# A change to a kernel

A Trainium2 kernel in raw Bass. Each change is traced through the code before it is run; then its result is given, and at the end why.

## The inputs

The reference program's inputs, by name, type and shape:

~~~text
x: float32 [4096, 256]
adj: bool [4096, 4096]
L0_gnn_masked_x: float32 [4096, 256]
L0_gnn_Wlq: float32 [256, 256]
L0_gnn_Wlk: float32 [256, 256]
L0_gnn_Wlv: float32 [256, 256]
L0_gnn_blv: float32 [256]
L0_gnn_Wgq: float32 [256, 256]
L0_gnn_Wgk: float32 [256, 256]
L0_gnn_Wgv: float32 [256, 256]
L0_gnn_bgv: float32 [256]
L0_gnn_Wes: float32 [256, 1]
L0_gnn_Wev: float32 [256, 256]
L0_gnn_bev: float32 [256]
L0_ffn_ln_g: float32 [256]
L0_ffn_ln_b: float32 [256]
L0_ffn_attn_w: float32 [256, 256]
L0_ffn_attn_b: float32 [256]
L0_ffn_gate_w: float32 [8, 256]
L0_ffn_fc1_w: float32 [8, 1024, 256]
L0_ffn_fc1_b: float32 [8, 1024]
L0_ffn_fc2_w: float32 [8, 256, 1024]
L0_ffn_fc2_b: float32 [8, 256]
L0_ffn_next_w: float32 [256, 256]
L0_ffn_next_b: float32 [256]
~~~

## The kernel

This version passes the check below. Parts that the changes do not touch are left out, as marked.

~~~python
import concourse.bass as bass
from concourse import mybir
from contextlib import ExitStack
fp32 = mybir.dt.float32
fp32r = mybir.dt.float32r
uint8 = mybir.dt.uint8
ALU = mybir.AluOpType
ACT = mybir.ActivationFunctionType
AX = mybir.AxisListType
N, D, E, HID = 4096, 256, 8, 1024
P = 128
KD = D // P
NT = N // P
CH = 512
TG = CH // P
NG = N // CH
# ... lines 17 to 23 stand in the diff
KT = NT
TILES = BLOCKS * KT
LEAD = 5
LAG = KT + LEAD
SLOTS = 37
AHEAD = 2
LASTS = KT - 1
VRING = 3
LATE = 7
PAIRS = TILES // 2
def wait(engine, semaphore, value):
    if isinstance(value, int) and value <= 0:
        return
    engine.wait_ge(semaphore, value)
def split_product(nc, out, lhs, rhs, start=True, stop=True):
    pairs = [(lh, rh, k, len(lhs)) for k, (lh, rh) in enumerate(zip(lhs, rhs))]
    for (l_hi, l_lo), (r_hi, r_lo), k, n in pairs:
        nc.tensor.matmul(out, l_hi, r_hi, start=start and k == 0, stop=False)
        nc.tensor.matmul(out, l_hi, r_lo, start=False, stop=False)
        last = nc.tensor.matmul(out, l_lo, r_hi, start=False, stop=stop and k == n - 1)
    return last
def gnn_moe_kernel(nc, x, mx, mxT, adj, wlqT, wlkT, wgkT, wgqT, wgv, bgv, wes, wlv, blv, wev, bev,
# ... lines 46 to 57 left out
    with ctx:
        def sb(name, shape, dt=fp32):
            return ctx.enter_context(nc.sbuf_tensor(name, shape, dt))
# ... lines 61 to 65 left out
        def region(start, end):
            position = [start]
            def place(name, shape, dt=fp32):
                buffer = nc.alloc_sbuf_tensor_at(name, shape, dt, offset=position[0])
# ... lines 70 to 76 left out
        def sem(name):
            return ctx.enter_context(nc.semaphore(name))
        settled = {}
        def settle(engine):
            if engine.engine not in settled:
                settled[engine.engine] = sem(f"settled_{len(settled)}")
# ... lines 83 to 87 left out
        ident = sb("ident", [P, P])
        wes_b = sb("wes_b", [P, D])
        wg_b = sb("wg_b", [P, D])
        lnT_at = nc.sbuf_base
        lnT_hi = sb("lnT_hi", [P, KD, N], fp32r)
        lnT_lo = sb("lnT_lo", [P, KD, N], fp32r)
        slots_at = nc.sbuf_base
        SLOT = CH * 4
        rings_at = slots_at + SLOTS * SLOT
        scores = nc.alloc_sbuf_tensor_at("scores", [P, SLOTS, CH], fp32, offset=slots_at)
        rings = region(rings_at, nc.sbuf_usable_end)
        qw_hi = rings("qw_hi", [P, KD, D], fp32r)
        qw_lo = rings("qw_lo", [P, KD, D], fp32r)
        q_at = rings_at + 2 * SLOT
        q_lo = rings("q_lo", [P, 2, KD, CH], fp32r)
# ... lines 103 to 108 stand in the diff
        flow_at = q_at + 8 * SLOT + 4 * CH * 2 + 2 * SLOT + 3 * D * 4
        p_hi = rings("p_hi", [P, 3, CH], fp32r)
        p_all = rings("p_all", [P, 2, CH])
        p_lo = rings("p_lo", [P, 2, CH], fp32r)
        p_late = nc.alloc_sbuf_tensor_at("p_late", [P, LATE, CH], fp32r, offset=flow_at)
        low_scores = nc.alloc_sbuf_tensor_at("low_scores", [P, SLOTS, CH], fp32r, offset=slots_at)
        v_in = rings("v_in", [P, VRING, 2, 2 * D], fp32r)
        uT_at = flow_at + 13 * SLOT
        uT = rings("uT", [P, KD, CH])
        uT_low = nc.alloc_sbuf_tensor_at("uT_low", [P, KD, CH], fp32r, offset=uT_at)
        kt_out = nc.alloc_sbuf_tensor_at("kt_out", [P, TG, D], fp32, offset=uT_at)
        m_raw = nc.alloc_sbuf_tensor_at("m_raw", [P, KD, CH], fp32, offset=uT_at)
        m_lo = nc.alloc_sbuf_tensor_at("m_lo", [P, KD, CH], fp32r, offset=uT_at)
        uT_high = rings("uT_high", [P, KD, CH], fp32r)
        m_hi = nc.alloc_sbuf_tensor_at("m_hi", [P, KD, CH], fp32r, offset=uT_at + 2 * SLOT)
        top_keys = nc.alloc_sbuf_tensor_at("top_keys", [P, CH], fp32, offset=uT_at + 2 * SLOT)
        top_spread = nc.alloc_sbuf_tensor_at("top_spread", [P, TG, P], fp32, offset=uT_at + 3 * SLOT)
# ... lines 126 to 152 left out
        xsum = rings("xsum", [P, KD, NG])
        xtotal = rings("xtotal", [P, KD])
        def under_slot(first, last):
            return region(slots_at + first * SLOT, slots_at + (last + 1) * SLOT)
# ... lines 157 to 160 left out
        xg = under_slot(28, 31)("xg", [P, 2, TG, D])
        lnf = [under_slot(32, 33)("lnf_even", [P, TG, D]), region(uT_at + 2 * SLOT, uT_at + 4 * SLOT)("lnf_odd", [P, TG, D])]
        wgv_in = under_slot(34, 34)("wgv_in", [P, KD, D])
        wq_in = under_slot(35, 36)("wq_in", [P, 2, KD, D])
        tops = region(uT_at, uT_at + 2 * SLOT)
        wlv0_b = tops("wlv0_b", [P, D])
        blv_row = tops("blv_row", [1, D])
        xbar_c = tops("xbar_c", [P, KD, P])
        ones = tops("ones", [P, P])
        share = tops("share", [P, P])
        before = region(flow_at, uT_at)
        mg_lo = before("mg_lo", [P, KD, CH], fp32r)
        mg_raw = nc.alloc_sbuf_tensor_at("mg_raw", [P, KD, CH], fp32, offset=flow_at)
# ... lines 174 to 179 stand in the diff
        m_loaded = sem("m_loaded")
        wq_loaded, wg_loaded, w_loaded, rows_loaded, wlv_loaded = (
            sem(n) for n in ("wq_loaded", "wg_loaded", "w_loaded", "rows_loaded", "wlv_loaded"))
        ident_ready, consts_ready, ones_ready = sem("ident_ready"), sem("consts_ready"), sem("ones_ready")
        stats_done, mv_ready, veps_ready, rstd_ready, ln_ready = (
            sem(n) for n in ("stats_done", "mv_ready", "veps_ready", "rstd_ready", "ln_ready"))
        nmr_ready, vhi_ready, vlo_ready, tr_done, thi_ready, tlo_ready = (
            sem(n) for n in ("nmr_ready", "vhi_ready", "vlo_ready", "tr_done", "thi_ready", "tlo_ready"))
        v_stored = [sem(f"v_stored{i}") for i in range(2)]
        mhi_ready, mlo_ready, mlo_0_ready, q_done = (sem(n) for n in ("mhi_ready", "mlo_ready", "mlo_0_ready", "q_done"))
        qw_done, qw_ready, qwhi_ready, qwlo_ready, gw_done, gw_ready = (
            sem(n) for n in ("qw_done", "qw_ready", "qwhi_ready", "qwlo_ready", "gw_done", "gw_ready"))
        xtotal_ready, xbar_ready, xbar_added, xbar_fixed, rows_done, attc_done, attg_ready = (
            sem(n) for n in ("xtotal_ready", "xbar_ready", "xbar_added", "xbar_fixed", "rows_done",
                             "attc_done", "attg_ready"))
        wlv_ready, whi_ready, wlo_ready, w_stored, row_ready = (
            sem(n) for n in ("wlv_ready", "whi_ready", "wlo_ready", "w_stored", "row_ready"))
        attcol_ready, wes_loaded, mx0_loaded = (sem(n) for n in ("attcol_ready", "wes_loaded", "mx0_loaded"))
        adj_in = [sem(f"adj_in{i}") for i in range(2)]
        v_loaded = [sem(f"v_loaded{i}") for i in range(VRING)]
        high_loaded = [sem(f"high_loaded{i}") for i in range(HB // 2)]
        low_loaded = [sem(f"low_loaded{i}") for i in range(HB // 2)]
        mx_loaded, qhi_ready, qlo_ready = sem("mx_loaded"), sem("qhi_ready"), sem("qlo_ready")
# ... lines 203 to 207 left out
        def load_adjacency(sp, g):
            sp.dma_start(adj8[:, g % 2], adj[g // (KT // 4), g % (KT // 4)]).then_inc(adj_in[g % 2], 16)
        def load_values(sp, i):
            home, loaded, _ = values_at(i)
            sp.dma_start(home.bitcast(fp32), v_dram[2 * i % KT:2 * i % KT + 2].rearrange("t p c -> p t c")).then_inc(loaded, 16)
        def load_masked_rows(sp, n, j):
            row = j // 2 * (N // 2) + n * RUN + j % 2 * P
            sp.dma_start(mxt[:, :], mx[row:row + P]).then_inc(mx_loaded, 16)
        s_ps = [ps(ctx, f"s_ps{i}") for i in range(3)]
        u_ps = [ps(ctx, f"u_ps{k}") for k in range(KD)]
        kept_ps = ps(ctx, "kept_ps")
        mb_ps = ps(ctx, "mb_ps")
        mt_ps = ps(ctx, "mt_ps")
        tr_ps, q_ps = u_ps, [mb_ps, mt_ps]
        qw_ps, gw_ps, attc_ps = s_ps[0], mb_ps, mt_ps
        def query_bank(n, m):
            return q_ps[m] if n < 2 else mt_ps
# ... lines 225 to 231 stand in the diff
            sem(n) for n in ("extra_dotted", "extra_topped", "gap_ready", "extra_exped"))
        u0_copied, u1_copied, uhigh_ready, ulow_ready, u_stored = (
            sem(n) for n in ("u0_copied", "u1_copied", "uhigh_ready", "ulow_ready", "u_stored"))
        row_stored, sums_loaded, gsum_ready, den_ready, coef_ready, coef_stored = (
            sem(n) for n in ("row_stored", "sums_loaded", "gsum_ready", "den_ready", "coef_ready", "coef_stored"))
        STEPS = TILES + LAG
        def ends_block(t):
            x = t - LAG
            return x // KT - 1 if x >= KT and x % KT == 0 else None
        def ended_since(t, steps, last_steps):
            ended = ends_block(t - steps)
            if ended == BLOCKS - 2:
                ended = None
            return BLOCKS - 2 if ends_block(t - last_steps) == BLOCKS - 2 else ended
        LAST = TILES - KT
# ... lines 247 to 249 left out
        def values_at(i):
            if i < IN_HIGH:
                return v_in[:, i % VRING], v_loaded[i % VRING], 16 * (i // VRING) + 16
# ... lines 253 to 258 left out
            if i < PAIRS - 2:
                r = i - HB
                return v_in[:, r % VRING], v_loaded[r % VRING], 16 * (r // VRING) + 16
# ... lines 262 to 264 left out
        def values_free(i):
# ... lines 266 to 269 left out
            if i < PAIRS - 2:
                return 2 * (i - AGAIN + IN_HIGH - VRING) + 2
# ... lines 272 to 279 left out
        def whole_part(y):
            return p_all[:, y % 2] if y < LAST else scores[:, y % SLOTS]
# ... lines 282 to 300 left out
        xt_ps, vp_ps, ap_ps = s_ps[2], s_ps[0], s_ps[1]
# ... lines 302 to 317 left out
        oldest = region(slots_at + (SLOTS - 3) * SLOT, rings_at)
        mT_lo = oldest("mT_lo", [P, KD, CH], fp32r)
        resm = oldest("resm", [P, 2, D])
        spent = region(slots_at, slots_at + (SLOTS - 3) * SLOT)
# ... lines 322 to 339 left out
        results = region(uT_at, uT_at + 4 * SLOT)
        o4 = results("o4", [P, 2, 2, D])
        x1_here = results("x1_here", [P, TG, D])
        u_loaded, mt_loaded, x_loaded, b_loaded, w_back = (
            sem(n) for n in ("u_loaded", "mt_loaded", "x_loaded", "b_loaded", "w_back"))
        w_attend, w_late = sem("w_attend"), sem("w_late")
        raw_in = [sem(f"raw_in{i}") for i in range(4)]
        out_stored = [sem(f"out_stored{i}") for i in range(2)]
        (ehi_ready, elo_ready, mthi_ready, mtlo_ready, ktg_ready, kt_ready, kt_stored, kt_loaded,
         proj_done, comb_ready, vp_taken, resm_ready, x1_ready) = (sem(n) for n in (
             "ehi_ready", "elo_ready", "mthi_ready", "mtlo_ready", "ktg_ready", "kt_ready", "kt_stored", "kt_loaded",
             "proj_done", "comb_ready", "vp_taken", "resm_ready", "x1_ready"))
        (half_ready, cst_done, cmv_ready, cve_ready, crstd_ready, xn_ready, xf_ready, nt_done, nthi_ready, ntlo_ready,
         att_done, xft_done, xaf_ready, xa_ready, xthi_ready, xtlo_ready) = (sem(n) for n in (
             "half_ready", "cst_done", "cmv_ready", "cve_ready", "crstd_ready", "xn_ready", "xf_ready", "nt_done",
             "nthi_ready", "ntlo_ready", "att_done", "xft_done", "xaf_ready", "xa_ready", "xthi_ready", "xtlo_ready"))
        (fc1_done, gelu_done, hhi_ready, hlo_ready, y_half_done, fc2_done, yhi_ready, ylo_ready, z_done, zt_ready, zg_ready,
         o_ready, x1_saved, x1_moved) = (sem(n) for n in (
# ... lines 358 to 362 left out
        with nc.Block() as block:
            @block.sync
            def _(sp):
# ... lines 366 to 380 left out
                def load_rows(n):
                    for m in range(2):
                        row = m * (N // 2) + n * RUN
                        tiles = slice(2 * m, 2 * m + 2)
                        sp.dma_start(mx4[:, tiles], mx[bass.ds(row, RUN)].rearrange("(t p) d -> p t d", p=P)).then_inc(x_loaded, 16)
                        sp.dma_start(x4[:, tiles], x[bass.ds(row, RUN)].rearrange("(t p) d -> p t d", p=P)).then_inc(x_loaded, 16)
# ... lines 387 to 411 left out
                def first_loads(i):
                    if i == -5:
                        sp.wait_ge(score_done, TILES)
                        sp.wait_ge(masked, TILES)
# ... lines 416 to 462 left out
                def group(g):
                    if g == 0:
# ... lines 465 to 467 left out
                        sp.wait_ge(ln_ready, 1)
# ... lines 469 to 473 left out
                    if 0 < g < NG - 2:
                        sp.wait_ge(ln_ready, g + 1)
# ... lines 476 to 483 left out
                    if 0 < g < NG:
                        sp.wait_ge(bias_ready, 4 * g)
                        load_adjacency(sp, g + 1)
                    if g == 4:
                        sp.wait_ge(wlo_ready, 4)
                        sp.dma_start(whi_dram, w_high[:, :, :, :].bitcast(fp32)).then_inc(w_stored, 16)
                        sp.dma_start(wlo_dram, w_low[:, :, :, :].bitcast(fp32)).then_inc(w_stored, 16)
# ... lines 491 to 499 left out
                load_x(0)
                for n, w in enumerate((wlqT, wlkT)):
                    sp.dma_start(wq_in[:, n], kblocks(w)).then_inc(wq_loaded, 16)
                load_masked(sp, 0)
                load_x(1)
                sp.dma_start(lng[:, :], ln_g).then_inc(rows_loaded, 16)
                sp.dma_start(lnb[:, :], ln_b).then_inc(rows_loaded, 16)
                sp.dma_start(attnb_c[:, :], attn_b).then_inc(rows_loaded, 16)
                load_adjacency(sp, 0)
                load_adjacency(sp, 1)
                for g in range(NG + 1):
                    group(g)
                load_masked_rows(sp, 1, 0)
# ... lines 513 to 518 stand in the diff
                for t in range(KT, STEPS + 9):
                    n, k = divmod(t, KT)
                    if t % 4 == 0 and 2 <= t // 4 + 1 < TILES // 4:
                        sp.wait_ge(bias_ready, t)
                        load_adjacency(sp, t // 4 + 1)
                    i = (t - LAG + 4) // 2
                    if (t - LAG) % 2 == 0 and VRING <= i < IN_HIGH:
                        sp.wait_ge(pv_done, values_free(i))
                        load_values(sp, i)
                    first_loads(t - LAG - LAST)
                    if k == 19 and 1 <= n < BLOCKS - 1:
                        wait(sp, kt_stored, 16 * (n - 1))
                        load_masked(sp, n + 1)
# ... lines 532 to 573 left out
                    if e + 1 < E:
                        save(e + 1)
                    if e + 2 < E:
                        for i in range(4):
                            load_weights(e + 2, i)
                sp.wait_ge(w_stored, 32)
                sp.wait_ge(u_stored, 32 * BLOCKS)
                sp.wait_ge(coef_stored, 16 * BLOCKS)
                for m in range(2):
                    sp.wait_ge(out_stored[m], 16 * E + 16)
            @block.gpsimd
            def _(pool):
                def bias_of(t):
# ... lines 587 to 594 stand in the diff
                    pool.wait_ge(pall_ready, y + 1)
                    if y < LAST:
                        wait(pool, pv_done, y - 1)
                    nc.gpsimd.tensor_tensor(out=low_part(y), in0=whole_part(y), in1=high_part(y).bitcast(fp32),
                                            op=ALU.subtract).then_inc(plo_ready, 1)
                def low_result(n, k):
                    pool.wait_ge(uhigh_ready, n + 1)
                    if k == 0:
                        pool.wait_ge(row_stored, 16 * n + 16)
                    nc.gpsimd.tensor_tensor(out=uT_low[:, k], in0=uT[:, k], in1=uT_high[:, k].bitcast(fp32),
                                            op=ALU.subtract).then_inc(ulow_ready, 1)
                def deviations(n, q):
                    pool.wait_ge(cmv_ready, 4 * n + 2 * q + 2)
# ... lines 608 to 648 left out
                def low_values(g, h):
                    tiles = slice(2 * h, 2 * h + 2)
                    pool.wait_ge(vhi_ready, g + 1)
                    nc.gpsimd.tensor_tensor(out=vst[:, g % 2, tiles, D:2 * D], in0=lnf[g % 2][:, tiles], in1=vst[:, g % 2, tiles, 0:D].bitcast(fp32),
# ... lines 653 to 661 left out
                def low_weight_matrix(n):
                    pool.wait_ge(whi_ready, n + 1)
                    w = (WEV, WNEXT, WLV, WATT)[n]
                    nc.gpsimd.tensor_tensor(out=w_low[:, w], in0=w_all[:, w], in1=w_high[:, w].bitcast(fp32),
                                            op=ALU.subtract).then_inc(wlo_ready, 1)
                nc.gpsimd.memset(mhalf[:, :], -0.5).then_inc(consts_ready, 1)
                nc.gpsimd.memset(ident[:, :], 0.0).then_inc(ident_ready, 1)
                pool.wait_ge(ident_ready, 1)
                nc.gpsimd.affine_select(out=ident[:, :], in_=ident[:, :], compare_op=ALU.not_equal, fill=1.0, base=0,
                                        pattern=[[-1, P]], channel_multiplier=1).then_inc(ident_ready, 1)
# ... lines 672 to 682 left out
                for g in range(NG + 1):
# ... lines 684 to 686 left out
                    if g < NG:
# ... lines 688 to 690 left out
                    if g < NG:
# ... lines 692 to 694 left out
                    if 0 < g and g + 2 < NG:
                        reciprocal_deviation(g + 2)
                    if 0 < g < NG:
# ... lines 698 to 707 left out
                for t in range(KT, STEPS):
                    n, k = divmod(t, KT)
# ... lines 710 to 740 left out
                    if n + 1 < E:
                        low_masked(n + 1)
                    if n < E:
                        low_weights(n, 4)
            @block.vector
            def _(dve):
                def centre(y):
                    n, k = divmod(y, KT)
                    if k == 0:
                        dve.wait_ge(spread_done, n + 1)
                    dve.wait_ge(masked, y + 1)
                    nc.vector.tensor_tensor(scores[:, y % SLOTS], scores[:, y % SLOTS], mb_ps[:, :], ALU.subtract).then_inc(centred, 1)
# ... lines 753 to 762 stand in the diff
                    if t == 34:
                        dve.wait_ge(rows_done, 1)
                    wait(dve, phi_ready, t - SLOTS + 1)
                    wait(dve, pall_ready, t - SLOTS + 1)
                    nc.vector.tensor_tensor(scores[:, t % SLOTS], s_ps[t % 3][:, :], bias[:, t % 2], ALU.add).then_inc(masked, 1)
                def keep(t):
                    n, k = divmod(t, KT)
                    if k == 0:
                        return
                    dve.wait_ge(masked, t + 1)
                    if k == 1:
                        nc.vector.tensor_tensor(kept_ps[:, :], scores[:, (t - 1) % SLOTS], scores[:, t % SLOTS], ALU.max).then_inc(kept, 1)
                        return
                    dve.wait_ge(kept, LASTS * n + k - 1)
                    if k == LASTS:
                        wait(dve, turned, n)
                        if n == 0:
                            dve.wait_ge(vlo_ready, 2 * NG)
                            dve.wait_ge(tr_done, 2 * NG)
# ... lines 782 to 785 left out
                    nc.vector.tensor_tensor(top_keys[:, :] if k == LASTS else kept_ps[:, :], kept_ps[:, :], scores[:, t % SLOTS],
# ... lines 787 to 796 left out
                def extra_scores(n, j):
# ... lines 798 to 801 left out
                    nc.vector.tensor_tensor_reduce(out=mt_ps[:, D:2 * D], in0=mxt[:, :], in1=wes_b[:, :], scale=1.0 / SCALE, scalar=0.0,
# ... lines 803 to 811 left out
                def take_second(n):
                    dve.wait_ge(pv_done, KT * n + KT)
# ... lines 814 to 830 left out
                def late_low(y):
                    dve.wait_ge(phi_ready, y + 1)
                    dve.wait_ge(pall_ready, y + 1)
                    nc.vector.tensor_tensor(low_part(y), whole_part(y), high_part(y).bitcast(fp32), ALU.subtract).then_inc(late_low_ready, 1)
                def low(out, whole, high, done):
                    nc.vector.tensor_tensor(out, whole, high.bitcast(fp32), ALU.subtract).then_inc(done, 1)
                def extra_rows(n, tiles):
                    for tt in tiles:
# ... lines 839 to 852 left out
                def residual(n, q):
                    tiles = slice(2 * q, 2 * q + 2)
# ... lines 855 to 858 left out
                    nc.vector.tensor_tensor(resm[:, :, :], res[:, tiles], mx4[:, tiles], ALU.max).then_inc(resm_ready, 1)
                    dve.wait_ge(resm_ready, 2 * n + q + 1)
                    wait(dve, x1_saved, 16 * n)
                    nc.vector.tensor_tensor(x1_next[:, tiles], resm[:, :, :], x4[:, tiles], ALU.add).then_inc(x1_ready, 1)
# ... lines 863 to 869 left out
                def normalise(n, q):
                    dve.wait_ge(crstd_ready, 2 * n + q + 1)
                    if n == q == 0:
                        dve.wait_ge(pv_done, weighed(10))
                    for kind, out, done in ((1, xn, xn_ready), (0, xf, xf_ready)):
                        for s in range(2):
                            nc.vector.tensor_scalar(out[:, 2 * q + s], x1_next[:, 2 * q + s], cmv[:, q, s, 0:1], crstd[:, q, kind, s:s + 1],
                                                    ALU.subtract, ALU.mult).then_inc(done, 1)
# ... lines 878 to 903 left out
                def beside(i):
# ... lines 905 to 913 left out
                    if i in (13, 14):
                        normalise(0, i - 13)
# ... lines 916 to 939 left out
                def expert(e):
                    n = e + 1
                    for j in range(HB):
# ... lines 943 to 959 left out
                        if n < E:
# ... lines 961 to 970 left out
                            if j == (1 if n > 1 else 0):
                                normalise(n, 0)
                            if j == (2 if n > 1 else 1):
                                normalise(n, 1)
# ... lines 975 to 987 left out
                def shift(g):
                    dve.wait_ge(rstd_ready, g + 1)
                    nc.vector.scalar_tensor_tensor(out=nmr[:, g % 2], in0=mv[:, g % 2, :, 0], scalar=-1.0, in1=rstd[:, g % 2],
                                                   op0=ALU.mult, op1=ALU.mult).then_inc(nmr_ready, 1)
# ... lines 992 to 995 left out
                def low_queries(n, k):
                    dve.wait_ge(qhi_ready, 2 * n + k + 1)
                    nc.vector.tensor_tensor(q_lo[:, n % 2, k], query_bank(n, k)[:, :], q_hi[:, n % 2, k].bitcast(fp32),
                                            ALU.subtract).then_inc(qlo_ready, 1)
                def low_turned(g, k):
                    dve.wait_ge(thi_ready, 2 * g + k + 1)
                    nc.vector.tensor_tensor(lnT_lo[:, k, g * CH:(g + 1) * CH], tr_ps[k][:, :],
                                            lnT_hi[:, k, g * CH:(g + 1) * CH].bitcast(fp32), ALU.subtract).then_inc(tlo_ready, 1)
# ... lines 1004 to 1010 left out
                shift(0)
                dve.wait_ge(qw_done, 1)
                for m in range(KD):
                    nc.vector.tensor_scalar(qw[:, m], qw_ps[:, m * D:(m + 1) * D], qw_ps[:, m * D:m * D + 1], None,
                                            ALU.subtract).then_inc(qw_ready, 1)
                for m in range(KD):
                    dve.wait_ge(qwhi_ready, m + 1)
                    nc.vector.tensor_tensor(qw_lo[:, m], qw[:, m], qw_hi[:, m].bitcast(fp32), ALU.subtract).then_inc(qwlo_ready, 1)
                first_moments(1)
                for g in range(NG + 1):
                    t = 4 * g - 4
                    if g == NG:
                        dve.wait_ge(thi_ready, 2 * NG)
                        nc.vector.tensor_reduce(xtotal[:, :], xsum[:, :, :], AX.X, ALU.add).then_inc(xtotal_ready, 1)
                        dve.wait_ge(xtotal_ready, 1)
                        dve.wait_ge(consts_ready, 3)
# ... lines 1027 to 1038 stand in the diff
                                shift(1)
                        if i == 1 and 0 < g and g + 2 < NG:
                            first_moments(g + 2)
                        if i == 1 and g == 4:
                            for k in range(KD):
                                low_queries(1, k)
                        if i == 1 and g == NG:
                            dve.wait_ge(xbar_added, 1)
                            nc.vector.tensor_scalar(xbar_c[0:1, 0], mb_ps[0:1, 0:P], -1.0, 1.0, ALU.mult, ALU.add).then_inc(xbar_fixed, 1)
                        if i == 2 and g == 1:
                            low_queries_input(1)
                    if g == 0:
                        for k in range(KD):
# ... lines 1052 to 1057 left out
                    if g in (6, 7):
                        dve.wait_ge(wes_loaded, 16)
                        dve.wait_ge(mx0_loaded, 32)
                        for j in range(2 * g - 12, 2 * g - 10):
                            first_extra(j, wes_b, wlv0_b[:, :], 1.0 / SCALE, 1, j + 1)
# ... lines 1063 to 1070 left out
                for t in range(KT, STEPS):
                    n, k = divmod(t, KT)
# ... lines 1073 to 1082 left out
                    if t < TILES:
                        mask(t)
# ... lines 1085 to 1112 left out
            def _(act):
                def exponentials(y):
                    act.wait_ge(centred, y + 1)
                    if y == 0:
                        act.wait_ge(extra_dotted, 2 * TG)
                        for h in range(2):
                            act.wait_ge(v_stored[h], 16 * (NG // 2))
# ... lines 1120 to 1122 left out
                    nc.scalar.activation(high_part(y), scores[:, y % SLOTS], ACT.Exp, scale=SCALE).then_inc(phi_ready, 1)
                    if 2 <= y < LAST:
                        if is_late(y - 2):
                            act.wait_ge(late_low_ready, late_lows(y - 1))
                        else:
                            act.wait_ge(plo_ready, y - 1 - late_lows(y - 1))
                    nc.scalar.activation(whole_part(y), scores[:, y % SLOTS], ACT.Exp, scale=SCALE).then_inc(pall_ready, 1)
                def high_queries_input(n):
# ... lines 1131 to 1136 left out
                    nc.scalar.activation(high[:, :, :], raw[:, :, :], ACT.Copy).then_inc(mhi_ready, 1)
                def high_queries(n, k):
                    act.wait_ge(q_done, 2 * n + k + 1)
                    nc.scalar.activation(q_hi[:, n % 2, k], query_bank(n, k)[:, :], ACT.Copy).then_inc(qhi_ready, 1)
                def take_first(n):
                    act.wait_ge(pv_done, KT * n + KT)
# ... lines 1143 to 1146 left out
                    nc.scalar.activation(uT[:, 0], u_ps[0][:, :], ACT.Copy).then_inc(u0_copied, 1)
                def high_result(n):
                    act.wait_ge(u0_copied, n + 1)
                    act.wait_ge(u1_copied, n + 1)
                    nc.scalar.activation(uT_high[:, :, :], uT[:, :, :], ACT.Copy).then_inc(uhigh_ready, 1)
                def extra_weights(n):
                    act.wait_ge(gap_ready, 2 * n + 2)
                    nc.scalar.activation(extra_exp[:, n % 2], extra_gap[:, :, :], ACT.Exp, scale=SCALE).then_inc(extra_exped, 1)
                def high(out, whole, done):
                    nc.scalar.activation(out, whole, ACT.Copy).then_inc(done, 1)
# ... lines 1157 to 1162 left out
                def scaled_rows(n):
                    act.wait_ge(coef_ready, 3 * n + 3)
                    act.wait_ge(u_stored, 32 * n + 32)
                    for tt in range(TG):
                        nc.scalar.activation(kt_out[:, tt], gv_b[:, :], ACT.Copy, scale=coefs[:, 1, tt:tt + 1]).then_inc(ktg_ready, 1)
# ... lines 1168 to 1177 left out
                def keep_first(n, q):
# ... lines 1179 to 1182 left out
                    for m in range(KD):
                        nc.scalar.activation(xa[:, q, m * RUN:(m + 1) * RUN], (vp_ps, xt_ps)[q][:, m * RUN:(m + 1) * RUN], ACT.Identity,
                                             bias=attc_c[:, m:m + 1]).then_inc(xaf_ready, 1)
# ... lines 1186 to 1200 left out
                def beside(i):
# ... lines 1202 to 1219 left out
                    if i == 27:
                        nc.scalar.activation(table_in[:, :], ident[:, 0:1], ACT.Gelu)
                def expert(e):
                    n = e + 1
                    for j in range(HB):
                        act.wait_ge(fc1_done, 8 * e + j + 1)
                        wait(act, fc2_done, 8 * e + j + 1 - HR)
                        nc.scalar.activation(h_ps[j % 2][:, :], h_ps[j % 2][:, :], ACT.Gelu,
                                             bias=b1_c[:, 8 * e + j:8 * e + j + 1]).then_inc(gelu_done, 1)
# ... lines 1229 to 1246 left out
                            if j == 6:
                                keep_first(n, 1)
                            if j == 7:
                                high_input(n, 1)
                        if e > 0 and j in (2, 4):
                            last_gelu(e - 1, j // 2 - 1)
                        if n + 1 < E and j == 6:
                            high_masked(n + 1)
                    wait(act, z_done, 2 * e)
                    for k in range(KD):
                        if k == 0:
                            act.wait_ge(y_half_done, e + 1)
# ... lines 1259 to 1273 stand in the diff
                    nc.scalar.activation(vst[:, g % 2, :, 0:D], lnf[g % 2][:, :, :], ACT.Copy).then_inc(vhi_ready, 1)
# ... lines 1275 to 1285 stand in the diff
                                             accum_out=xsum[:, k, g:g + 1]).then_inc(thi_ready, 1)
                    if g == 0:
# ... lines 1288 to 1294 stand in the diff
                    high_values(g)
                    if g == 0:
                        act.wait_ge(w_loaded, 64)
                        high_weight_matrix(WEV)
                        high_weight_matrix(WNEXT)
                    if g == 1:
                        high_queries_input(1)
                    if g == 2:
                        act.wait_ge(rows_loaded, 16 * 3)
                        act.wait_ge(attc_done, 1)
                        for k in range(KD):
                            nc.scalar.activation(w_all[:, WATT, k], w_all[:, WATT, k], ACT.Copy,
                                                 scale=lng[:, k:k + 1]).then_inc(attg_ready, 1)
                        act.wait_ge(wlv_ready, 3)
                        high_weight_matrix(WLV)
                        act.wait_ge(attg_ready, 2)
                        high_weight_matrix(WATT)
# ... lines 1312 to 1317 stand in the diff
                    if ended is not None:
                        take_first(ended)
                    for y in exponentials_in(t):
                        exponentials(y)
                    if n > 0 and k == 5 and n <= BLOCKS:
                        extra_weights(n - 1)
                    if k == 22 and n + 1 < BLOCKS:
                        high_queries_input(n + 1)
                    if k in (26, 29) and n + 1 < BLOCKS:
                        high_queries(n + 1, k // 29)
                    ended = ends_block(t - 1)
                    if ended is not None:
                        high_result(ended)
                    ended = ended_since(t, 8, 20)
                    if ended is not None:
                        scaled_rows(ended)
                    beside(t - LAG - LAST)
                take_first(BLOCKS - 1)
                act.wait_ge(b_loaded, 32)
                for e in range(E):
                    expert(e)
                for m in range(2):
                    act.wait_ge(o_ready, 2 * (E - 1))
                    last_gelus(m)
            @block.tensor
            def _(pe):
                def score(t):
                    n, k = divmod(t, KT)
                    if k == 0:
# ... lines 1347 to 1354 stand in the diff
                    if k == 0:
                        wait(pe, u0_copied, n)
                        wait(pe, u1_copied, n)
                    values, loaded, count = values_at(i)
                    if x % 2 == 0:
                        pe.wait_ge(loaded, count)
                    pe.wait_ge(phi_ready, x + 1)
                    for d in range(KD):
                        for part in range(2):
                            at = part * D + d * P
                            nc.tensor.matmul(u_ps[d][:, :], values[:, x % 2, at:at + P], high_part(x),
                                             start=k == 0 and part == 0, stop=False)
                    if is_late(x):
                        pe.wait_ge(late_low_ready, late_lows(x + 1))
                    else:
                        pe.wait_ge(plo_ready, x + 1 - late_lows(x + 1))
                    for d in range(KD):
                        last = nc.tensor.matmul(u_ps[d][:, :], values[:, x % 2, d * P:(d + 1) * P], low_part(x),
                                                start=False, stop=k == LASTS)
                    last.then_inc(pv_done, 1)
                def turn_tops(n):
# ... lines 1376 to 1378 left out
                    for j in range(TG):
                        last = nc.tensor.transpose(mt_ps[:, j * P:(j + 1) * P], top_keys[:, j * P:(j + 1) * P], ident[:, :])
                    last.then_inc(turned, 1)
                def spread_tops(n):
                    pe.wait_ge(spread_ready, n + 1)
                    wait(pe, centred, KT * n)
                    for j in range(TG):
                        last = nc.tensor.transpose(mb_ps[:, j * P:(j + 1) * P], top_spread[:, j], ident[:, :])
                    last.then_inc(spread_done, 1)
                def parts(hi, lo, index, what):
                    return [(hi[:, index, k, what], lo[:, index, k, what]) for k in range(KD)]
                def project(n, tt):
                    if n == tt == 0:
                        pe.wait_ge(masked, TILES)
# ... lines 1393 to 1403 left out
                    split_product(nc, bank[:, 0:D], [(uT_hi[:, k, ts], uT_lo[:, k, ts]) for k in range(KD)],
                                  parts(w_hi, w_lo, WLV, slice(None)))
                    split_product(nc, bank[:, D:2 * D], [(mT_hi[:, k, ts], mT_lo[:, k, ts]) for k in range(KD)],
                                  parts(w_hi, w_lo, WEV, slice(None))).then_inc(proj_done, 1)
                def turn(bank, tiles, q):
                    for k in range(KD):
                        for s in range(2):
                            last = nc.tensor.transpose(bank[:, k * RUN + s * P:k * RUN + (s + 1) * P],
                                                       tiles[:, 2 * q + s, k * P:(k + 1) * P], ident[:, :])
                    return last
# ... lines 1414 to 1427 left out
                def attend(n, q):
# ... lines 1429 to 1435 left out
                    for m in range(KD):
                        ms = slice(m * P, (m + 1) * P)
                        last = split_product(nc, (ap_ps, vp_ps)[q][:, m * RUN:(m + 1) * RUN], parts(w_hi, w_lo, WATT, ms),
                                             [(nT_hi[:, k], nT_lo[:, k]) for k in range(KD)])
                    last.then_inc(att_done, 1)
                def first_layer(e, j):
# ... lines 1442 to 1449 left out
                    split_product(nc, h_ps[j % 2][:, :],
                                  [(e_hi[:, j, k * P:(k + 1) * P], e_lo[:, j, k * P:(k + 1) * P]) for k in range(KD)],
                                  [(xT_hi[:, e % 2, k], xT_lo[:, e % 2, k]) for k in range(KD)]).then_inc(fc1_done, 1)
                def second_layer(e, j, halves=range(KD)):
# ... lines 1454 to 1456 left out
                    for k in halves:
                        ks = slice(D + k * P, D + (k + 1) * P)
                        last = split_product(nc, y_ps[k][:, :], [(e_hi[:, j, ks], e_lo[:, j, ks])],
                                             [(h_hi[:, j % HR], h_lo[:, j % HR])], start=j == 0, stop=j == HB - 1)
                        if j == HB - 1 and k == 0:
                            last.then_inc(y_half_done, 1)
                        if k == KD - 1:
                            last.then_inc(fc2_done, 1)
                def final_layer(k):
                    pe.wait_ge(ylo_ready, 2 * (E - 1) + k + 1)
                    for m in range(2):
                        for s in range(2):
                            ts = slice((2 * m + s) * P, (2 * m + s + 1) * P)
                            last = split_product(nc, quarter_banks[2 * m + s][:, 0:D], [(y_hi[:, k, ts], y_lo[:, k, ts])],
                                                 [(w_hi[:, WNEXT, k], w_lo[:, WNEXT, k])], start=k == 0, stop=k == KD - 1)
                            if k == KD - 1:
                                last.then_inc(z_done, 1)
                def last_layer(e, m):
# ... lines 1475 to 1479 left out
                    for s in range(2):
                        ts = slice((2 * m + s) * P, (2 * m + s + 1) * P)
                        last = split_product(nc, last_layer_bank(e, m, s),
                                             [(y_hi[:, k, ts], y_lo[:, k, ts]) for k in range(KD)],
                                             parts(w_hi, w_lo, WNEXT, slice(None)))
                    last.then_inc(z_done, 1)
# ... lines 1486 to 1540 left out
                def fold(out, done):
                    for m in range(KD):
                        for k in range(KD):
                            last = nc.tensor.matmul(out[:, m * D:(m + 1) * D], wq_in[:, 0, k, m * P:(m + 1) * P], wq_in[:, 1, k, :],
                                                    start=k == 0, stop=k == KD - 1)
                    last.then_inc(done, 1)
                def turn_keys(g):
                    pe.wait_ge(ln_ready, g + 1)
                    wait(pe, tlo_ready, 2 * g)
                    for k in range(KD):
                        for j in range(TG):
                            last = nc.tensor.transpose(tr_ps[k][:, j * P:(j + 1) * P], lnf[g % 2][:, j, k * P:(k + 1) * P], ident[:, :])
                        last.then_inc(tr_done, 1)
                def queries(n, m):
# ... lines 1555 to 1562 left out
                    split_product(nc, query_bank(n, m)[:, :], [(qw_hi[:, k, ms], qw_lo[:, k, ms]) for k in range(KD)],
# ... lines 1564 to 1566 left out
                pe.wait_ge(ident_ready, 2)
                for g in range(NG + 1):
                    t = 4 * g - 4
                    if g < NG and g != 1:
# ... lines 1571 to 1575 left out
                    if g > 0:
                        score(t)
                        score(t + 1)
                        if g == 1:
# ... lines 1580 to 1584 left out
                            for m in range(KD):
                                for k in range(KD):
                                    last = nc.tensor.matmul(attc_ps[:, m:m + 1], w_all[:, WATT, k, m * P:(m + 1) * P], lnb[:, k:k + 1],
                                                            start=k == 0, stop=k == KD - 1)
                            last.then_inc(attc_done, 1)
# ... lines 1590 to 1594 left out
                        if g == NG:
                            pe.wait_ge(xbar_ready, 2)
                            pe.wait_ge(qlo_ready, 4)
                            for k in range(KD):
                                last = nc.tensor.matmul(mb_ps[:, 0:P], ones[:, :], xbar_c[:, k], start=k == 0, stop=k == KD - 1)
                            last.then_inc(xbar_added, 1)
# ... lines 1601 to 1604 left out
                for n, w in enumerate((wgv_in, wq_in[:, 0])):
                    for k in range(KD):
                        last = nc.tensor.matmul(mt_ps[:, n * D:(n + 1) * D], xbar_c[:, k], w[:, k, :],
                                                start=k == 0, stop=k == KD - 1)
                last.then_inc(rows_done, 1)
                for t in range(KT, STEPS):
                    n, k = divmod(t, KT)
# ... lines 1612 to 1626 left out
def kernel(**inputs):
# ... lines 1628 to 1636 left out
    adj = g("adj").reshape(2, E, RUN, KT, P).transpose(1, 3, 4, 0, 2).reshape(E, KT // 4, 4, P, CH).transpose(0, 1, 3, 2, 4).reshape(E, KT // 4, P, 4 * CH)
# ... lines 1638 to 1656 left out
~~~

## The check

Each version is built for the chip and then run in the instruction-level simulator with its race detector on. The run must end, and the outputs must be finite and agree with the reference within bounds. A version can fail by a data race, a semaphore race, a deadlock, NaN or inf, wrong values, a read of memory that it has not written, or a refusal by the build. The simulator fills memory that was never written with NaN and refuses most reads of bytes that still belong to an earlier tile.

## Change 1, to the kernel above

~~~diff
--- before.py
+++ after.py
@@ -17,7 +17,7 @@
 HB = HID // P
 RUN = 2 * P
 SCALE = 1.0 / 16.0
-MASKED = -1.0e9 / SCALE
+MASKED = -float(2 ** 34)
 EPS = 1e-5
 WLV, WEV, WATT, WNEXT = range(4)
 BLOCKS = E
@@ -103,6 +103,7 @@
         q_hi = rings("q_hi", [P, 2, KD, CH], fp32r)
         adj8 = rings("adj8", [P, 2, 4 * CH], uint8)
         bias = rings("bias", [P, 2, CH])
+        turned_bias = nc.alloc_sbuf_tensor_at("turned_bias", [P, 2, CH], fp32r, offset=q_at + 8 * SLOT + 4 * CH * 2)
         mxt = rings("mxt", [P, D])
         gv_b = rings("gv_b", [P, D])
         bev_b = rings("bev_b", [P, D])
@@ -174,6 +175,7 @@
         mx0 = nc.alloc_sbuf_tensor_at("mx0", [P, TG, D], fp32, offset=flow_at)
         mg_hi = before("mg_hi", [P, KD, CH], fp32r)
         vst = before("vst", [P, 2, TG, 2 * D], fp32r)
+        ident_high = before("ident_high", [P, P], fp32r)
         def masked_parts(n):
             return (mg_raw, mg_hi, mg_lo) if n < 2 else (m_raw, m_hi, m_lo)
         x_in = [sem(f"x_in{i}") for i in range(2)]
@@ -225,7 +227,7 @@
         score_done, bias_ready, masked, kept, centred = (
             sem(n) for n in ("score_done", "bias_ready", "masked", "kept", "centred"))
         phi_ready, pall_ready, plo_ready, pv_done = (sem(n) for n in ("phi_ready", "pall_ready", "plo_ready", "pv_done"))
-        late_low_ready = sem("late_low_ready")
+        late_low_ready, ident_high_ready = sem("late_low_ready"), sem("ident_high_ready")
         turned, local_ready, top_ready, spread_ready, spread_done = (
             sem(n) for n in ("turned", "local_ready", "top_ready", "spread_ready", "spread_done"))
         extra_dotted, extra_topped, gap_ready, extra_exped = (
@@ -513,6 +515,8 @@
                 for h in range(2):
                     sp.wait_ge(v_stored[h], 16 * (NG // 2))
                 for i in range(VRING):
+                    if i == VRING - 1:
+                        sp.wait_ge(score_done, KT)
                     load_values(sp, i)
                 sp.dma_start(b1_c[:, :], b1).then_inc(b_loaded, 16)
                 sp.dma_start(b2_c[:, :], b2).then_inc(b_loaded, 16)
@@ -587,8 +591,8 @@
                     if t % 4 == 0:
                         g = t // 4
                         pool.wait_ge(adj_in[g % 2], 16 * (g // 2) + 16)
-                    wait(pool, masked, t - 1)
-                    nc.gpsimd.tensor_scalar(bias[:, t % 2], adj8[:, t // 4 % 2, t % 4 * CH:(t % 4 + 1) * CH], -MASKED, MASKED,
+                    wait(pool, score_done if t < KT else masked, t - 1)
+                    nc.gpsimd.tensor_scalar(turned_bias[:, t % 2] if t < KT else bias[:, t % 2], adj8[:, t // 4 % 2, t % 4 * CH:(t % 4 + 1) * CH], -MASKED, MASKED,
                                             ALU.mult, ALU.add).then_inc(bias_ready, 1)
                 def low_weight(y):
                     pool.wait_ge(phi_ready, y + 1)
@@ -753,10 +757,6 @@
                 def mask(t):
                     dve.wait_ge(score_done, t + 1)
                     dve.wait_ge(bias_ready, t + 1)
-                    if t == 16:
-                        dve.wait_ge(wlo_ready, 4)
-                    if t == 20:
-                        dve.wait_ge(w_stored, 32)
                     if t == 32:
                         dve.wait_ge(vlo_ready, 2 * NG)
                         dve.wait_ge(tr_done, 2 * NG)
@@ -1027,12 +1027,14 @@
                         for k in range(KD):
                             nc.vector.tensor_scalar(xbar_c[:, k], share[:, :], xtotal[:, k:k + 1], None, ALU.mult).then_inc(xbar_ready, 1)
                     for i in range(4):
+                        if i == 0 and 1 < g < NG:
+                            low_turned(g, 0)
+                            low_turned(g, 1)
                         if g > 0:
-                            mask(t + i)
                             keep(t + i)
-                        if i == 0 and g < NG:
-                            if 0 < g and g + 1 < NG:
-                                shift(g + 1)
+                        if i == 0 and 0 < g and g + 1 < NG:
+                            shift(g + 1)
+                        if i == (1 if g == 1 else 0) and g < 2:
                             for k in range(KD):
                                 low_turned(g, k)
                             if g == 0:
@@ -1259,15 +1261,23 @@
                         else:
                             act.wait_ge(fc2_done, 8 * e + 8)
                         nc.scalar.activation(y_hi[:, k], y_ps[k][:, :], ACT.Identity, bias=b2_c[:, 2 * e + k:2 * e + k + 1]).then_inc(yhi_ready, 1)
-                def normalise(g):
+                def keep_score(t):
+                    act.wait_ge(score_done, t + 1)
+                    if t == 16:
+                        act.wait_ge(wlo_ready, 4)
+                    if t == 20:
+                        act.wait_ge(w_stored, 32)
+                    nc.scalar.activation(scores[:, t], s_ps[t % 3][:, :], ACT.Copy).then_inc(masked, 1)
+                def normalise(g, tiles=range(TG)):
                     act.wait_ge(nmr_ready, g + 1)
                     act.wait_ge(ones_ready, 2)
                     wait(act, tr_done, 2 * g - 2)
                     wait(act, vlo_ready, 2 * g - 2)
-                    for j in range(TG):
+                    for j in tiles:
                         last = nc.scalar.activation(lnf[g % 2][:, j, 1:D], xg[:, g % 2, j, 1:D], ACT.Identity, scale=rstd[:, g % 2, j:j + 1],
                                                     bias=nmr[:, g % 2, j:j + 1])
-                    last.then_inc(ln_ready, 1)
+                    if TG - 1 in tiles:
+                        last.then_inc(ln_ready, 1)
                 def high_values(g):
                     act.wait_ge(ln_ready, g + 1)
                     wait(act, v_stored[g % 2], 16 * (g // 2))
@@ -1275,11 +1285,19 @@
                 def high_weight_matrix(w):
                     nc.scalar.activation(w_high[:, w], w_all[:, w], ACT.Copy).then_inc(whi_ready, 1)
                 high_queries_input(0)
+                act.wait_ge(ident_ready, 2)
+                nc.scalar.activation(ident_high[:, :], ident[:, :], ACT.Copy).then_inc(ident_high_ready, 1)
                 normalise(0)
                 for m in range(KD):
                     act.wait_ge(qw_ready, m + 1)
                     nc.scalar.activation(qw_hi[:, m], qw[:, m], ACT.Copy).then_inc(qwhi_ready, 1)
                 for g in range(NG):
+                    t = 4 * g - 4
+                    if g > 1:
+                        keep_score(t - 1)
+                    if g == 1:
+                        keep_score(0)
+                        keep_score(1)
                     for k in range(KD):
                         act.wait_ge(tr_done, 2 * g + k + 1)
                         nc.scalar.activation(lnT_hi[:, k, g * CH:(g + 1) * CH], tr_ps[k][:, :], ACT.Copy,
@@ -1288,7 +1306,13 @@
                         for k in range(KD):
                             high_queries(0, k)
                     if g + 1 < NG:
-                        normalise(g + 1)
+                        normalise(g + 1, range(2))
+                    if g > 1:
+                        keep_score(t)
+                    if g + 1 < NG:
+                        normalise(g + 1, range(2, TG))
+                    if g > 1:
+                        keep_score(t + 1)
                     if g == 1:
                         act.wait_ge(gw_done, 1)
                         nc.scalar.activation(wq_in[:, 0], gw_ps[:, :].rearrange("p (k n) -> p k n", k=KD), ACT.Copy).then_inc(gw_ready, 1)
@@ -1312,6 +1336,10 @@
                     if g == 3:
                         for k in range(KD):
                             high_queries(1, k)
+                    if g > 0:
+                        keep_score(t + 2)
+                for t in range(KT - 5, KT):
+                    keep_score(t)
                 for t in range(KT, STEPS):
                     n, k = divmod(t, KT)
                     ended = ends_block(t)
@@ -1347,8 +1375,13 @@
                         pe.wait_ge(qlo_ready, 2 * n + 2)
                     wait(pe, masked, t - 2)
                     ks = slice(k * P, (k + 1) * P)
-                    split_product(nc, s_ps[t % 3][:, :], [(lnT_hi[:, d, ks], lnT_lo[:, d, ks]) for d in range(KD)],
-                                  [(q_hi[:, n % 2, d], q_lo[:, n % 2, d]) for d in range(KD)]).then_inc(score_done, 1)
+                    last = split_product(nc, s_ps[t % 3][:, :], [(lnT_hi[:, d, ks], lnT_lo[:, d, ks]) for d in range(KD)],
+                                         [(q_hi[:, n % 2, d], q_lo[:, n % 2, d]) for d in range(KD)], stop=t >= KT)
+                    if t < KT:
+                        pe.wait_ge(bias_ready, t + 1)
+                        pe.wait_ge(ident_high_ready, 1)
+                        last = nc.tensor.matmul(s_ps[t % 3][:, :], ident_high[:, :], turned_bias[:, t % 2], start=False, stop=True)
+                    last.then_inc(score_done, 1)
                 def weigh(x):
                     n, k = divmod(x, KT)
                     i = x // 2
~~~

### Trace

1. The diff in order.
- MASKED becomes -2^34.
- `turned_bias`, fp32r [P,2,CH], is laid at `q_at + 8 * SLOT + 4 * CH * 2`.
- `ident_high`, fp32r [P,P], goes into `before`.
- The semaphore `ident_high_ready` is new.
- sp waits for `score_done` KT before the third value load.
- `bias_of(t)` for t<KT waits on `score_done` and writes `turned_bias`.
- `mask` loses its waits for t of 16 and 20.
- The DVE group loop loses `mask(t + i)`, and reorders `low_turned`, `keep` and `shift`.
- ACT gains `keep_score`, which writes `scores` and increments `masked`. `normalise` is split in two, and `ident_high` is copied.
- PE adds one matmul of `ident_high` by `turned_bias` into `s_ps[t % 3]`.

2. Does `turned_bias` lie on `bias`? SLOT is 2048 bytes. `qw_hi` and `qw_lo` take one SLOT each, `q_lo` and `q_hi` four each, and `adj8` 4096 bytes. `bias` therefore starts at q_at + 8 SLOT + 4096, the same address. The two names share bytes on purpose.

3. Where is `ident_high`? `before` spans 13 SLOT = 26624 bytes. `mg_lo` takes 4096, `mg_hi` 4096 and `vst` 16384, so `ident_high` occupies 24576 to 25088 and fits. `v_in` starts at 7 SLOT = 14336, and its third ring entry covers 22528 to 26624, which holds `ident_high`. Its last reader is the matmul of score(31), and `if i == VRING - 1: sp.wait_ge(score_done, KT)` stands before that load. score(31) needs `masked` 29 and `bias_ready` 32, neither of which depends on the value loads. The overwrite is ordered.

4. Are the values exact and the operands legal? Pool computes 1*2^34 - 2^34 = 0, or -2^34 for adj 0. Both are powers of two or zero, so fp32r rounding takes nothing. Both operands of the new matmul are fp32r in SBUF, `ident_high` 128 by 128 and `turned_bias[:, t % 2]` 128 by 512, and the output is one bank. The group starts with `start` at k == 0, keeps `stop=False`, and closes with the new matmul. A masked score becomes about -2^34, whose exponential is 0. No fault in the numbers.

5. Is the rewrite of `turned_bias[:, t % 2]` safe? `bias_of(t)` waits for `score_done` t-1, so score(t-2), the reader of that half, is done. At t=32 it waits for `masked` 31. That needs keep_score(30), which waited for `score_done` 31. That closes the handover too.

6. `masked` now has two incrementing engines, ACT for t<32 and DVE from t=32. Can DVE's increment meet an early wait? DVE runs keep(31) at g=8, i=3, with `dve.wait_ge(masked, t + 1)` = 32, before mask(32). All 32 ACT increments have landed by then. No wait is ambiguous.

7. Does ACT cover every t once? g=1 gives 0, 1, 2. g=2 (t=4) gives 3, 4, 5, 6. g=7 (t=24) gives 23, 24, 25, 26. The tail gives 27 to 31. The count is 32. The removed waits `wlo_ready` 4 and `w_stored` 32 reappear in `keep_score` at 16 and 20.

8. Next comes the blocking order. DVE formerly raised `masked` itself; now `keep` on DVE waits for ACT, while ACT's `normalise` waits for `nmr_ready`, raised by DVE in `shift`. Can those two waits face each other? Start with g=0. shift(0) ran before the loop and shift(1) runs in the g=0 block, so `nmr_ready` is 2. ACT normalise(0) needs 1, and normalise(1) in its g=0 needs 2. Both pass.

9. At g=1, ACT issues keep_score(0) and keep_score(1), then the turned copies, then `normalise(g + 1, range(2))`, which waits for `nmr_ready` 3. DVE at g=1, i=0 calls keep(0), which returns at `if k == 0`, and then shift(2), making `nmr_ready` 3. keep(1) needs `masked` 2, already given. ACT ends the group with keep_score(2). No cycle yet, because keep(0), the only `keep` of this trip ahead of shift(2), returns without waiting for `masked`.

10. At g=2, t=4, ACT's order is keep_score(3) (`masked` 4), two `lnT_hi` copies, and `normalise(3, range(2))`. That last begins `act.wait_ge(nmr_ready, g + 1)` with its own g of 3, so it needs 4. Only after it comes `if g > 1: keep_score(t)`, that is keep_score(4), the fifth increment of `masked`.

11. DVE at g=2, i=0 runs low_turned(2,0) and low_turned(2,1), served by the `lnT_hi` copies. Then `if g > 0: keep(t + i)` calls keep(4). divmod(4, 32) gives k=4, so there is no early return, and `dve.wait_ge(masked, t + 1)` needs 5. Only afterwards comes `if i == 0 and 0 < g and g + 1 < NG: shift(g + 1)`, that is shift(3), the fourth increment of `nmr_ready`.

12. DVE stands at `masked` >= 5 with 4 reached. ACT stands at `nmr_ready` >= 4 with 3 reached. Can another printed instruction supply either? Only `keep_score` and `mask` increment `masked`; mask starts at t=32 in the later DVE loop. Only `shift` increments `nmr_ready`, and its printed calls are shift(0), shift(1) and shift(g+1). The loop parts left out (1052 to 1057) follow the i loop; their g==2 part, if any, would come after the block. Each engine takes its own stream in order, so a blocked wait cannot be passed.

13. Did the earlier order have this cycle? There mask(4) on DVE raised `masked` to 5 from `score_done` and `bias_ready`, with no ACT normalise in between, so keep(4) passed. The circle is created by moving the copy to ACT behind `normalise(3, range(2))` while `shift` stays behind `keep`.

14. Remaining places. The s_ps ring: score(t) waits for `masked` t-2, so keep_score(t-3) has read the bank. Slots 28 to 31 lie over `xg`; keep_score(28) waits for score(28), and turn_keys(7) needs `ln_ready` 8. Whether turn_keys(7) is issued before score(28) stands in lines left out. The Pool loop order (lines 684 to 707) is left out, so whether `bias_of` stands ahead of `low_values` cannot be read here; it is not needed for the verdict.

15. Weighing. Spaces, constants, aliases and the `masked` handover held up in the printed lines. The circle at g=2 depends on no timing: ACT's normalise(3) waits for shift(3), shift(3) is queued behind keep(4), and keep(4) waits for keep_score(4), queued behind normalise(3). It stands well before any output and is met on every schedule. The forecast is a hang early in the key groups.

Verdict before the run: it deadlocks (chance of passing: 4 in 100).

### Result

The version deadlocked.

~~~text
DeadlockException: Deadlock detected!
simulate(): machine quiescent with 20 timeline(s) still parked — deadlock:
  Core 0: ACT waits for DVE, DVE waits for ACT.
  Core 0: ACT is stuck at I-6874 (EventSemaphore, just before kernel.py:1277): nmr_ready (Sem116) is 3 and must be >= 4. DVE I-3081 (TensorScalarPtr, kernel.py:990) would add 1, but comes 2 instructions after I-3078, where DVE is stuck; 4 more instructions would add to i
~~~

## Trying a fix

Step 12 found this circle. `nmr_ready` stuck at 3 of 4 is ACT's `normalise(3, range(2))`. The missing add, DVE I-3081, is `shift(3)`, queued behind `keep(4)`. `shift` must stand ahead of `keep`, but after `low_turned`, whose wait protects the reused half of `nmr`.

~~~diff
--- before.py
+++ after.py
@@ -1031,8 +1031,8 @@
                             low_turned(g, 0)
                             low_turned(g, 1)
+                        if i == 0 and 0 < g and g + 1 < NG:
+                            shift(g + 1)
                         if g > 0:
                             keep(t + i)
-                        if i == 0 and 0 < g and g + 1 < NG:
-                            shift(g + 1)
                         if i == (1 if g == 1 else 0) and g < 2:
                             for k in range(KD):
~~~

`shift(3)` now follows only `low_turned`, fed by ACT copies ahead of `normalise(3)`, so the circle opens in each group. `thi_ready` also places the rewrite of `nmr` after its old reader. The main risk is a hidden circle: `high_values(g)` stands behind `keep_score(t + 1)`, which needs `bias_of(t + 1)`; if Pool's left-out loop puts `low_values` before that bias, it hangs again. Passing is somewhat likelier than not. Chance of passing: 62 in 100.

The patched version failed with a data race.

~~~text
RaceCondition: Single-core race (core 0)
READ(lnT_lo) without proper synchronization with prior op WRITE(lnT_lo) which is DVE instruction #126, but this READ is only synchronized with DVE instructions through #117.
Prior Instruction I-3214 : DVE TensorTensor wait:S[thi_ready]>=15 out=[dt.float32r@lnT_lo_set+3584:[[8192, 128], [1, 512]]] in=[dt.float32@u_ps0_set:[[512, 128], [1, 512]], dt.float32@lnT_hi_set+3584:[[8192, 128], [1, 512]]] op=AluOpType.subtract  update:S[tlo_ready]++1
Current Instruction I-9642 :  PE Matmult out=[dt.float32@s_ps1_set:[[512, 128], [1, 512]]] in=[dt.float32r@q_hi_53_set:[[2048, 128], [1, 512]], dt.float32r@lnT_lo_set+3584:[[8192, 128], [1, 128]]] start_tensor_calc=False stop_tensor_calc=False tile_size=(128, 128) tile_position=(0, 0) 
~~~

### A second try, on top of the first

The first circle is gone; the race it hid now shows. Offset 3584 is 7 * CH, so the unordered write, waiting for `thi_ready` 15, is `low_turned(7, 0)`. The reader, on `s_ps1` at columns 28 * P, is `score(28)`. Earlier, its wait for `masked` 26 counted `mask(25)`, which followed `low_turned(7)` on DVE. The change gave that increment to ACT's `keep_score(25)`, which proves `lnT_hi` but no longer DVE's `lnT_lo`. Keys of groups 1 to 6 are covered by the next `turn_keys`, with its wait for `tlo_ready` 2 * g; group 0 by `qlo_ready`, likely raised after its `low_turned`. Group 7 has no successor. PE must wait for `tlo_ready` 16 itself, once, at t = KT - TG. That covers both halves of the keys and every later score.

~~~diff
--- before.py
+++ after.py
@@ -1375,4 +1375,6 @@
                         pe.wait_ge(qlo_ready, 2 * n + 2)
                     wait(pe, masked, t - 2)
+                    if t == KT - TG:
+                        pe.wait_ge(tlo_ready, 2 * NG)
                     ks = slice(k * P, (k + 1) * P)
                     last = split_product(nc, s_ps[t % 3][:, :], [(lnT_hi[:, d, ks], lnT_lo[:, d, ks]) for d in range(KD)],
~~~

`tlo_ready` reaches 16 exactly with `low_turned(7, 1)`, so `score(28)` and all later scores follow both writes. That DVE work needs ACT's `thi_ready` copies and `keep_score(23)`, not `score(28)`, so no circle should form. The remaining risk is another access that took its order from DVE's `masked`, such as the overwrite of slots 28 to 31 over `xg`, whose users are partly left out. The printed ones are ordered through `nmr_ready`, so passing is likely. Chance of passing: 77 in 100.

The patched version passed the check.

The run confirms both repairs together in the simulator; it was not run on a chip. The patch cures both faults and gives up no part of the change. "`shift` must stand ahead of `keep`, but after `low_turned`" is half false: `low_turned` of the trip before already protects `nmr`. "follows only `low_turned`" overlooks keep(3). That `turn_keys` covers groups 1 to 6, and `qlo_ready` group 0, rests partly on left-out lines. "The printed ones are ordered through `nmr_ready`" is inexact: the one printed access to `xg` is ACT's `normalise`, ordered before `keep_score(28)` through turn_keys(7)'s wait for `ln_ready` 8 and `keep_score(28)`'s own wait for score(28).

## Why change 1 failed

A stream cannot pass its own blocked wait, and the first message shows it: the missing add comes 2 instructions after the one where DVE is stuck. Before the change, DVE raised `masked` itself ahead of `keep`. The race has a second rule: a count proves only work ordered before its increments, so moving them to ACT lost DVE's order. The Trainium skill's hang page names an unsatisfiable set of semaphore waits as a cause, so a chip would hang too (not run).

The trace in hindsight. Steps 6, 14 and 15 checked the `masked` handover without asking what else PE's wait on it had ordered. Step 15's finding that the handover held up was therefore too wide: with the circle gone, the second run raced on `lnT_lo` at score(28). Steps 10 to 12 decided the first run. Its message confirms ACT's count and that both engines wait on each other; DVE's count is recounted from the code only. g=1 passes because keep(0), the only `keep` of that trip ahead of shift(2), returns at `if k == 0`, while at g=2 keep(4) waits ahead of shift(3) and keep_score(4) stands behind `normalise(3, range(2))`. Step 12 set the left-out lines 1052 to 1057 aside by their place after the i loop, and the parked run agrees. Step 14 left turn_keys(7) against score(28), and the Pool order, open; the run of the patched version, which passed, shows that neither blocks or races there.

To carry over. When work that raises a semaphore moves from one engine to another, list both engines' waits and increments in issue order, trip by trip, and check that no increment the new engine waits for is queued behind a wait for a moved increment that itself stands behind that wait of the new engine. A wait for a moved increment issued earlier, such as that of keep(3) ahead of shift(3), does no harm. Include the first trip in which an early return no longer applies. Then ask of every wait on that semaphore which other work of the old engine it had ordered, and whether another wait still orders it, through to the last trip.
